# A change to a kernel

A Trainium2 kernel in raw Bass. Each change is traced through the code before it is run; then its result is given, and at the end why.

## The inputs

The reference program's inputs, by name, type and shape:

~~~text
x: float32 [4, 512, 128]
ctx_1024: float32 [4, 32, 128]
mask_BxS2_bk0: bool [4, 32]
mask_BxSxS2_if1: int32 [4, 512, 32]
g_xattn: float32 [4]
g_ffn: float32 [4]
L0_xattn_Wq: float32 [128, 128]
L0_xattn_bq: float32 [128]
L0_xattn_Wk: float32 [128, 128]
L0_xattn_bk: float32 [128]
L0_xattn_Wv: float32 [128, 128]
L0_xattn_bv: float32 [128]
L0_xattn_Wo: float32 [128, 128]
L0_xattn_bo: float32 [128]
L0_ffn_weight: float32 [128, 128]
L0_ffn_bias: float32 [128]
L0_ffn_delta_w: float32 [128, 4]
L0_ffn_delta_act: float32 [1]
L1_xattn_Wq: float32 [128, 128]
L1_xattn_bq: float32 [128]
L1_xattn_Wk: float32 [128, 128]
L1_xattn_bk: float32 [128]
L1_xattn_Wv: float32 [128, 128]
L1_xattn_bv: float32 [128]
L1_xattn_Wo: float32 [128, 128]
L1_xattn_bo: float32 [128]
L1_ffn_Wr: float32 [128, 8]
L1_ffn_br: float32 [8]
L1_ffn_W1: float32 [8, 128, 512]
L1_ffn_b1: float32 [8, 512]
L1_ffn_g1: float32 [8, 512]
L1_ffn_be1: float32 [8, 512]
L1_ffn_W2: float32 [8, 512, 128]
L1_ffn_b2: float32 [8, 128]
L1_ffn_g2: float32 [8, 128]
L1_ffn_be2: float32 [8, 128]
L2_xattn_ln1_g: float32 [128]
L2_xattn_ln1_b: float32 [128]
L2_xattn_ln2_g: float32 [128]
L2_xattn_ln2_b: float32 [128]
L2_xattn_Wq: float32 [128, 1024]
L2_xattn_Wkv: float32 [128, 2048]
L2_xattn_Wo: float32 [1024, 128]
L2_ffn_w_ln1: float32 [128]
L2_ffn_Wq: float32 [128, 1024]
L2_ffn_Wkva: float32 [128, 48]
L2_ffn_Wkvb: float32 [16, 512]
L2_ffn_Wo: float32 [1024, 128]
L2_ffn_w_ln2: float32 [128]
L2_ffn_Wgate: float32 [128, 8]
L2_ffn_expert_bias: float32 [8]
L2_ffn_Wg: float32 [8, 128, 64]
L2_ffn_Wu: float32 [8, 128, 64]
L2_ffn_Wd: float32 [8, 64, 128]
L2_ffn_sWg: float32 [1, 128, 64]
L2_ffn_sWu: float32 [1, 128, 64]
L2_ffn_sWd: float32 [1, 64, 128]
L3_xattn_rms_scale: float32 [128]
L3_xattn_q_w: float32 [4, 128, 32]
L3_xattn_kv_w: float32 [2, 1, 128, 32]
L3_xattn_out_w: float32 [4, 32, 128]
L3_ffn_gate_w: float32 [64, 128]
L3_ffn_gate_bias: float32 [64]
L3_ffn_eg_w: float32 [64, 64, 128]
L3_ffn_eu_w: float32 [64, 64, 128]
L3_ffn_ed_w: float32 [64, 128, 64]
L3_ffn_sg_w: float32 [128, 128]
L3_ffn_su_w: float32 [128, 128]
L3_ffn_sd_w: float32 [128, 128]
~~~

## The kernel

This version passes the check below. Parts that the changes do not touch are left out, as marked.

~~~python
import concourse.bass as bass
from concourse import mybir
from collections import namedtuple
from contextlib import ExitStack
import numpy as np
FP32 = mybir.dt.float32
BF16 = mybir.dt.bfloat16
I32 = mybir.dt.int32
ALU = mybir.AluOpType
ACT = mybir.ActivationFunctionType
AX = mybir.AxisListType
P = 128
B, S, D = 4, 512, 128
T = S // P
K = 32
# ... lines 16 to 19 left out
H1, HD1 = 16, 8
H2, HD2 = 16, 64
PAIRS = H2 * HD2 // P
# ... lines 23 to 35 left out
def record(**fields):
    return namedtuple("Record", fields)(**fields)
def flamingo_kernel(nc, a, at, early_at, out):
    with ExitStack() as ctx:
        sem_sets = ({}, {})
        def sems(parity, *names):
            for n in names:
                if n not in sem_sets[parity]:
                    sem_sets[parity][n] = ctx.enter_context(nc.semaphore(f"{n}_{'even' if parity == 0 else 'odd'}"))
            return record(**{n: sem_sets[parity][n] for n in names})
        def clear_set(sp, parity):
            for q in sem_sets[parity].values():
# ... lines 48 to 53 left out
        def bank(i, n=1):
            return psum[:, 512 * i:512 * (i + n)]
        def chained(eng, sem, start=0):
            count = [start]
            def link(instruction):
                count[0] += 1
                instruction.then_inc(sem, 1)
                eng.wait_ge(sem, count[0])
# ... lines 62 to 74 left out
        region_a = sb("region_a", [P, 5 * H2 * HD2 + PAIRS * NK2])
        region_b = sb("region_b", [P, PAIRS * S])
        region_c = sb("region_c", [P, T * H2 * HD2])
# ... lines 78 to 84 left out
        hmask1, hmask3 = resident("hmask1", H1), resident("hmask3", H3)
# ... lines 86 to 95 left out
        wq2, wkv2, wo2 = resident("wq2", H2 * HD2), resident("wkv2", 2 * H2 * HD2), resident("wo2", PAIRS, D)
# ... lines 97 to 106 left out
        mq2, mqt2 = early("mq2", H2, HD2), early("mqt2", 4, D)
# ... lines 108 to 122 left out
        mqa = sb("mqa", [P, H2, 64])
        mqb = sb("mqb", [P, H2, 64])
# ... lines 125 to 149 left out
        kblk1 = sb("kblk1", [P, H1, K])
# ... lines 151 to 163 left out
        qt = part(region_b, 0, [P, S])
        big = part(region_c, 0, [P, T, 512])
        probs = part(region_c, T * 512, [P, T, 512])
        pt = sb("pt", [P, 2, 512])
        red = sb("red", [P, T * H1])
        red2 = sb("red2", [P, T * H1])
        qtt = part(region_b, 0, [P, PAIRS, S])
        ktt = part(region_a, 5 * H2 * HD2, [P, PAIRS, NK2])
        kvt = sb("kvt", [P, NK2])
        vtok = part(region_a, 0, [P, 5, H2 * HD2])
        aot = part(region_c, 0, [P, PAIRS, S])
        mask1 = part(pt[:, 0, :], 0, [P, T, K]).bitcast(I32)
        psb = sb("psb", [P, 3, NK2])
        ptb = sb("ptb", [P, 2, 5, P])
        nmax = sb("nmax", [P, T * H2])
        psum_of = sb("psum_of", [P, T * H2])
        rinv = sb("rinv", [P, T * H2])
        latv = sb("latv", [P, T, 2 * LAT])
        qpad = sb("qpad", [P, 2, S])
# ... lines 183 to 199 left out
        gate_t = pt[0:E8, 0, :]
        def over(ap, axis, shape):
            return ap.unsqueeze(axis).broadcast_to(shape)
        def fp4_quantise(link, xb, groups, exp2_d, work, amax, scale):
            n = xb.shape[1]
            wide = [P, n, 32]
            w = record(a=work[0], b=work[1])
            link(nc.vector.tensor_reduce(amax, xb, AX.X, ALU.max, apply_absolute_value=True))
# ... lines 208 to 211 left out
            link(nc.vector.reciprocal(amax, scale))
            link(nc.vector.tensor_tensor(w.a, xb, over(amax, 2, wide), ALU.mult))
# ... lines 214 to 216 left out
            link(nc.vector.tensor_tensor(w.a, w.a, w.b, ALU.add))
            link(nc.vector.tensor_tensor(w.a, w.a, w.b, ALU.subtract))
            return nc.vector.tensor_tensor(w.a, w.a, over(scale, 2, wide), ALU.mult)
        b1_parts = part(region_c, 2048, [E8, 3, F1 // 2]).bitcast(BF16)
        w2_gained = nc.dram_tensor("w2_gained", (P, E8 * FC, D), FP32, kind="Internal").ap()
        s = sems(0, "zeroed", "loaded", "act", "dve", "pool", "pe", "rows", "wq_ready", "w2_scaled")
        big_r = big[:, 0, 0:P].rearrange("p (g k) -> p g k", k=32)
        big_r2 = big[:, 1, 0:P].rearrange("p (g k) -> p g k", k=32)
        with nc.Block() as block:
# ... lines 226 to 228 left out
            def _(sp):
                sp.dma_start(region_b[:, :], a["early"]).then_inc(s.loaded, 16)
                for j in range(6):
                    lo, hi = third * j, (third * (j + 1) if j < 5 else a["weights"].shape[1])
                    sp.dma_start(weights[:, lo:hi], a["weights"][:, lo:hi]).then_inc(s.loaded, 16)
# ... lines 234 to 243 left out
            def _(act):
# ... lines 245 to 256 left out
                link(nc.scalar.activation(mqa[:, :, 32:48],
                                          bank(0)[:, 0:256].rearrange("p (h l) -> p h l", l=LAT),
                                          ACT.Copy, scale=rtmp[:, 0:1]))
                act.wait_ge(s.pe, 2)
                link(nc.scalar.activation(mvo[:, :, :], bank(1).rearrange("p (c d) -> p c d", c=4),
                                          ACT.Copy))
                act.wait_ge(s.wq_ready, 2)
                link(nc.scalar.activation(wqt0[:, :], bank(2)[:, 0:P], ACT.Copy))
# ... lines 265 to 305 left out
            def _(dve):
# ... lines 307 to 311 left out
                nc.vector.memset(qpad[:, :, :], 0.0)
# ... lines 313 to 317 left out
                link(fp4_quantise(link, fw0[:, :, :], 4, exp2_w[:, :], (big_r, big_r2), red[:, 0:4], red2[:, 0:4]))
                nc.vector.tensor_scalar(scale3[:, :], rs3[:, :], 1.0, None, ALU.add).then_inc(s.wq_ready, 1)
# ... lines 320 to 342 left out
                nc.vector.tensor_tensor(bias2[:, :], psum[:, 4 * 512:6 * 512], b2, ALU.add)
                nc.vector.tensor_tensor(w2[:, :, :], w2[:, :, :], over(g1[:, :], 2, [P, E8 * FC, D]),
# ... lines 345 to 351 left out
        NORM = ("stat", "mv", "rstd", "xn", "xt", "xnt")
# ... lines 353 to 358 left out
        def norm_rstd(pool, s, second_eps=None):
            pool.wait_ge(s.mv, T)
            link = chained(pool, s.rstd)
            if second_eps is None:
                link(nc.gpsimd.tensor_scalar(rtmp[:, :], mv[:, :, 1], LN_EPS, None, ALU.add))
                nc.gpsimd.tensor_tensor(rstd[:, :], rtmp[:, :], neg_half[:, :], ALU.pow).then_inc(s.rstd, 1)
                return
            link(nc.gpsimd.tensor_scalar(rtmp[:, :], mv[:, :, 1], 1.0 + second_eps, second_eps * LN_EPS,
                                         ALU.mult, ALU.add))
            nc.gpsimd.tensor_tensor(rstd2[:, :], rtmp[:, :], neg_half[:, :], ALU.pow).then_inc(s.rstd, 1)
        def norm_apply(dve, s, steps, scale, dst, sem):
            dve.wait_ge(s.rstd, steps)
            for t in range(T):
                nc.vector.tensor_scalar(dst[:, t, :], x[:, t, :], mv[:, t, 0:1], scale[:, t:t + 1],
                                        ALU.subtract, ALU.mult).then_inc(sem, 1)
        def transpose_tokens(pe, s, src, dst):
            for t in range(T):
# ... lines 376 to 382 stand in the diff
            if stage in (None, 0):
# ... lines 384 to 394 stand in the diff
        def top2_vector(dve, link, s, logits, bias):
            l8, e8, c8 = lg[:, :, 0:8], lge[:, :, 0:8], comb[:, :, 0:8]
            wide = [P, T, 8]
            link(nc.vector.tensor_tensor(l8, logits, over(bias[:, :], 1, wide), ALU.add))
            for t in range(T):
                mm = nc.vector.max(m8[:, t, :], lg[:, t, 0:8])
            link(mm)
            nc.vector.tensor_tensor(e8, l8, m8[:, :, 0:1].broadcast_to(wide), ALU.subtract).then_inc(s.gshift, 1)
            link(nc.vector.tensor_tensor(c8, l8, m8[:, :, 1:2].broadcast_to(wide), ALU.is_ge))
            dve.wait_ge(s.gexp, 1)
            link(nc.vector.tensor_tensor(c8, c8, e8, ALU.mult))
            link(nc.vector.tensor_reduce(gsum[:, :], c8, AX.X, ALU.add))
            link(nc.vector.reciprocal(gsum[:, :], gsum[:, :]))
            nc.vector.tensor_tensor(c8, c8, over(gsum[:, :], 2, wide), ALU.mult).then_inc(s.comb, 1)
# ... lines 409 to 415 stand in the diff
        f2 = sems(1, *NORM, "pq", "cosm", "sinm", "rot", "lat", "latv", "vq", "s", "mx", "ex", "tp", "pev", "cev", "o", "ri", "on", "qp", "pn", "y", "y1")
        e2 = sems(0, *NORM, "logits", "gshift", "gexp", "comb", "g", "silu", "hu", "hc", "ht", "hts", "y", "dve", "x")
        a3 = sems(1, *NORM, "q", "cosm", "sinm", "qt", "sc", "shifted", "exp", "p", "pt", "pts", "y", "dve")
        e3 = sems(0, *NORM, "logits", "sig", "comb", "g", "silu", "hu", "hc", "ht", "hts", "y", "dve", "x", "stored")
        def context_block(b):
            s = c0
            with nc.Block() as block:
                @block.sync
                def _(sp):
                    clear_set(sp, 0)
# ... lines 426 to 458 left out
                def _(act):
# ... lines 460 to 464 left out
                    nc.scalar.activation(ctx_nt[:, :], bank(3)[:, 0:K], ACT.Copy).then_inc(s.cact, 1)
# ... lines 466 to 468 left out
                    nc.scalar.activation(vt3[:, :], bank(6)[:, 0:K], ACT.Copy).then_inc(s.cact, 1)
                    act.wait_ge(s.vo, 2)
                    nc.scalar.activation(vo1[:, :, :], bank(2).rearrange("p (c d) -> p c d", c=4), ACT.Copy)
                    act.wait_ge(s.vo, 3)
                    nc.scalar.activation(vo3[:, :], bank(4)[:, 0:P], ACT.Copy).then_inc(s.cact, 1)
                @block.gpsimd
                def _(pool):
# ... lines 476 to 478 left out
                    link(nc.gpsimd.tensor_tensor(hr[0:K, 0, 0:1], hr[0:K, 0, 0:1], mv[0:K, 0, 1:2], ALU.add))
                    link(nc.gpsimd.tensor_scalar(hr[0:K, 0, 0:1], hr[0:K, 0, 0:1], 1e-6, None, ALU.add))
                    link(nc.gpsimd.tensor_scalar(hr[0:K, 0, 1:2], mv[0:K, 0, 1:2], LN_EPS, None, ALU.add))
                    link(nc.gpsimd.tensor_tensor(hr[0:K, 1, 0:2], hr[0:K, 0, 0:2], neg_half[0:K, 0:2], ALU.pow))
                    pool.wait_ge(s.kv, 4)
                    for dst, src in ((kblk1, kt1), (vblk1, vt1)):
                        nc.gpsimd.tensor_tensor(dst[:, :, :], over(src[:, :], 1, [P, H1, K]),
                                                over(hmask1[:, :], 2, [P, H1, K]), ALU.mult).then_inc(s.blk, 1)
                    pool.wait_ge(s.cact, 2)
                    pool.wait_ge(s.kvx, 1)
                    for dst, src in ((kblk3, kt3[:, 0, :]), (vblk3, vt3[:, :])):
                        nc.gpsimd.tensor_tensor(dst[:, :, :], over(src, 1, [P, H3, K]),
                                                over(hmask3[:, :], 2, [P, H3, K]), ALU.mult).then_inc(s.blk, 1)
                @block.vector
                def _(dve):
# ... lines 494 to 498 left out
                    for cap, fill in ((cap0, ATTN_FILL), (cap3, GEMMA_FILL)):
                        link(nc.vector.tensor_copy(cap[:, :], mask0[:, :]))
                        link(nc.vector.tensor_scalar(captmp[:, 0, :], cap[:, :], -fill, fill, ALU.mult, ALU.add))
                        link(nc.vector.scalar_tensor_tensor(out=cap[:, :], in0=cap[:, :], scalar=BIG,
                                                            in1=captmp[:, 0, :], op0=ALU.mult, op1=ALU.add))
                    link(nc.vector.tensor_scalar(cap1[:, :, :], mask1[:, :, :], 0.0, None, ALU.not_equal))
                    link(nc.vector.tensor_scalar(captmp[:, :, :], cap1[:, :, :], -ATTN_FILL, ATTN_FILL, ALU.mult, ALU.add))
                    link(nc.vector.scalar_tensor_tensor(out=cap1[:, :, :], in0=cap1[:, :, :], scalar=BIG,
                                                        in1=captmp[:, :, :], op0=ALU.mult, op1=ALU.add))
# ... lines 508 to 512 left out
                    nc.vector.tensor_tensor(vo0[:, :], bank(1)[0:K, 0:D], bo0[0:K, :], ALU.add)
# ... lines 514 to 516 left out
                    nc.vector.tensor_tensor(kt3[:, 0, :], kt3[:, 0, :], kt3[:, 1, :], ALU.add).then_inc(s.kvx, 1)
        def small_attention(s, layer, rstd_eps, heads, scale):
            width = heads * K
            cap = cap0 if layer == 0 else cap3
            g = T * heads
            with nc.Block() as block:
# ... lines 523 to 533 left out
                def _(dve):
# ... lines 535 to 537 left out
                    if layer == 3:
                        dve.wait_ge(s.q, 2)
                        nc.vector.tensor_tensor(qt[:, :], bank(1), cosq3[:, :], ALU.mult).then_inc(s.cosm, 1)
                        nc.vector.tensor_tensor(pt[:, 0, :], bank(2), sinq3[:, :], ALU.mult).then_inc(s.cosm, 1)
                        dve.wait_ge(s.cosm, 2)
                        nc.vector.tensor_tensor(qt[:, :], qt[:, :], pt[:, 0, :], ALU.add).then_inc(s.qt, 1)
                    dve.wait_ge(s.sc, 1)
                    softmax_vector(dve, link, s, bank(3)[:, 0:T * width].rearrange("p (g k) -> p g k", k=K),
                                   over(cap[:, :], 1, [P, g, K]), g)
                    dve.wait_ge(s.y, 1)
                    nc.vector.scalar_tensor_tensor(out=x[:, :, :], in0=bank(5).rearrange("p (t d) -> p t d", t=T),
                                                   scalar=gate[:, 0, layer:layer + 1], in1=x[:, :, :],
                                                   op0=ALU.mult, op1=ALU.add)
                @block.scalar
                def _(act):
                    act.wait_ge(s.xt, 1)
                    nc.scalar.activation(xnt[:, :], bank(0), ACT.Copy).then_inc(s.xnt, 1)
                    if layer == 0:
                        act.wait_ge(s.q, 1)
                        nc.scalar.activation(qt[:, :], bank(1), ACT.Identity, bias=wq0s[:, 0:1],
                                             scale=scale).then_inc(s.qt, 1)
                    softmax_exp(act, s, g)
                    act.wait_ge(s.pt, 1)
                    nc.scalar.activation(pt[0:width, 0, :], bank(4)[0:width, :], ACT.Copy).then_inc(s.pts, 1)
                @block.tensor
                def _(pe):
# ... lines 564 to 571 left out
                    pe.wait_ge(s.qt, 1)
                    keys = kt0[:, :] if layer == 0 else kblk3[:, :, :].rearrange("p h k -> p (h k)")
                    for t in range(T):
                        mm = nc.tensor.matmul(bank(3)[:, width * t:width * (t + 1)], qt[:, P * t:P * (t + 1)],
                                              keys, start=True, stop=True)
                    mm.then_inc(s.sc, 1)
                    pe.wait_ge(s.p, 1)
                    for t in range(T):
                        mm = nc.tensor.transpose(bank(4)[0:width, P * t:P * (t + 1)],
                                                 probs[:, 0, width * t:width * (t + 1)], ident[:, :])
                    mm.then_inc(s.pt, 1)
                    pe.wait_ge(s.pts, 1)
                    vo = vo0 if layer == 0 else vo3
                    for t in range(T):
                        mm = nc.tensor.matmul(bank(5)[:, P * t:P * (t + 1)], pt[0:width, 0, P * t:P * (t + 1)],
                                              vo[:, :], start=True, stop=True)
                    mm.then_inc(s.y, 1)
        def fp4_block():
            s = f0
            with nc.Block() as block:
# ... lines 592 to 598 left out
                def _(dve):
# ... lines 600 to 606 left out
                    fp4_quantise(link, blocks_of, 16, exp2_a[:, 0:1].broadcast_to([P, 16]), (q, tmp),
                                 red[:, 0:16], red2[:, 0:16]).then_inc(s.xn, T)
                    dve.wait_ge(s.y, 1)
                    link(nc.vector.tensor_tensor(acc[:, :, :], bank(1).rearrange("p (t d) -> p t d", t=T),
                                                 over(fb0[:, :], 1, [P, T, D]), ALU.add))
                    nc.vector.scalar_tensor_tensor(out=x[:, :, :], in0=acc[:, :, :], scalar=gate[:, 1, 0:1],
                                                   in1=x[:, :, :], op0=ALU.mult, op1=ALU.add)
                @block.scalar
                def _(act):
                    act.wait_ge(s.xt, 1)
                    nc.scalar.activation(xnt[:, :], bank(0), ACT.Copy).then_inc(s.xnt, 1)
                @block.tensor
                def _(pe):
                    transpose_tokens(pe, s, xn, bank(0))
                    pe.wait_ge(s.xnt, 1)
                    for t in range(T):
                        mm = nc.tensor.matmul(bank(1)[:, P * t:P * (t + 1)], xnt[:, P * t:P * (t + 1)], wqt0[:, :],
                                              start=True, stop=True)
# ... lines 625 to 630 stand in the diff
                    clear_set(sp, 1)
# ... lines 632 to 637 stand in the diff
                    norm_stats(dve, s, x)
                    norm_apply(dve, s, 2, rstd, xn, s.xn)
# ... lines 640 to 649 stand in the diff
                    nc.vector.scalar_tensor_tensor(out=x[:, :, :], in0=acc[:, :, :], scalar=gate[:, 0, 1:2],
                                                   in1=x[:, :, :], op0=ALU.mult, op1=ALU.add)
                @block.scalar
                def _(act):
                    act.wait_ge(s.xt, 1)
                    nc.scalar.activation(xnt[:, :], bank(0), ACT.Copy).then_inc(s.xnt, 1)
                    act.wait_ge(s.q, 1)
                    nc.scalar.activation(qt[:, :], bank(1), ACT.Identity, bias=bq1s[:, 0:1],
                                         scale=float(HD1) ** -0.5).then_inc(s.qt, 1)
                    def copy(t):
                        act.wait_ge(s.pt, t + 1)
                        if t >= 2:
                            act.wait_ge(s.y, t - 1)
                        nc.scalar.activation(pt[:, t % 2, :], bank(4 + t % 2), ACT.Copy).then_inc(s.pts, 1)
                    for t in range(T):
                        softmax_exp(act, s, H1, t)
                        if t >= 1:
                            copy(t - 1)
                    copy(T - 1)
                @block.tensor
                def _(pe):
                    transpose_tokens(pe, s, xn, bank(0))
                    pe.wait_ge(s.xnt, 1)
# ... lines 673 to 700 stand in the diff
            with nc.Block() as block:
                @block.sync
                def _(sp):
                    clear_set(sp, 0)
                    sp.wait_ge(experts_1, 32)
                @block.gpsimd
                def _(pool):
                    norm_rstd(pool, s)
                    link = chained(pool, s.pool)
                    def hidden(i):
                        pool.wait_ge(s.hmv, i + 1)
                        link(nc.gpsimd.tensor_scalar(hr[:, i % 2, 0:1], hmv[:, i % 2, 1:2], LN_EPS, None, ALU.add))
# ... lines 713 to 716 left out
                    def rows_scale(e):
                        pool.wait_ge(s.ymv, T * (e + 1))
                        link(nc.gpsimd.tensor_scalar(rtmp[:, :], mv[:, :, 1], LN_EPS, None, ALU.add))
                        link(nc.gpsimd.tensor_tensor(rtmp[:, :], rtmp[:, :], neg_half[:, :], ALU.pow))
                        nc.gpsimd.tensor_tensor(rstd2[:, :], rtmp[:, :], comb[:, :, e], ALU.mult).then_inc(s.yrstd, 1)
                    def rows_gain(e):
                        pool.wait_ge(s.yn, T * (e + 1))
                        y = ysb[:, e % 2, :, :]
                        nc.gpsimd.tensor_tensor(y, y, over(g2[:, D * e:D * e + D], 1, [P, T, D]),
                                                ALU.mult).then_inc(s.ygain, 1)
                    def rows_add(e):
# ... lines 728 to 730 left out
                        nc.gpsimd.tensor_tensor(acc[:, :, :], acc[:, :, :], ysb[:, e % 2, :, :],
                                                ALU.add).then_inc(s.acc, 1)
                    for i in range(n_items + 7):
                        if i < n_items:
                            hidden(i)
                        for lag, stage in ((4, rows_scale), (5, rows_gain), (6, rows_add)):
                            if i >= T + lag and (i - lag) % T == 0:
                                stage((i - lag) // T - 1)
                @block.scalar
                def _(act):
                    act.wait_ge(s.xt, 1)
                    nc.scalar.activation(xnt[:, :], bank(0), ACT.Copy).then_inc(s.xnt, 1)
# ... lines 743 to 749 left out
                    def copy_hidden(i):
# ... lines 751 to 753 left out
                        nc.scalar.activation(htb[:, i % 2, :], bank(3 + i % 2), ACT.Copy).then_inc(s.hts, 1)
# ... lines 755 to 759 left out
                    for i in range(n_items + 4):
                        if i == 2:
                            act.wait_ge(s.gt, 1)
                            nc.scalar.activation(gate_t, bank(7)[0:E8, :], ACT.Copy).then_inc(s.gts, 1)
# ... lines 764 to 770 left out
                def _(dve):
# ... lines 772 to 787 left out
                    def rows_bias(e):
# ... lines 789 to 791 left out
                        nc.vector.tensor_tensor(ysb[:, e % 2, :, :], bank(5 + e % 2).rearrange("p (t d) -> p t d", t=T),
                                                over(bias2[:, D * e:D * e + D], 1, [P, T, D]), ALU.add).then_inc(s.yb, 1)
# ... lines 794 to 807 left out
                    for i in range(n_items + 6):
# ... lines 809 to 815 left out
                        for lag, stage in ((3, rows_bias), (4, rows_stats), (5, rows_norm)):
                            if i >= T + lag and (i - lag) % T == 0:
                                stage((i - lag) // T - 1)
                    dve.wait_ge(s.acc, E8)
                    nc.vector.scalar_tensor_tensor(out=x[:, :, :], in0=acc[:, :, :], scalar=gate[:, 1, 1:2],
                                                   in1=x[:, :, :], op0=ALU.mult, op1=ALU.add)
                @block.tensor
                def _(pe):
# ... lines 824 to 847 left out
                    def turn(i):
                        pe.wait_ge(s.hn, i + 1)
                        if i >= 2:
                            pe.wait_ge(s.hts, i - 1)
                        for c in range(FC):
                            mm = nc.tensor.transpose(bank(3 + i % 2)[:, P * c:P * (c + 1)],
                                                     hn[:, i % 2, P * c:P * (c + 1)], ident[:, :])
                        mm.then_inc(s.ht, 1)
# ... lines 856 to 867 left out
                    for i in range(n_items + 3):
# ... lines 869 to 872 left out
                        if 2 <= i <= n_items + 1:
                            turn(i - 2)
                        if i >= 3:
                            down(i - 3)
        def attend(s, spec):
            n_items = H2 * T
            per = P // spec.vw
            groups = H2 // per
            def s_bank(i):
                return psum[:, 1024 * (i % 2):1024 * (i % 2) + 1024]
            def t_bank(i):
                return bank(4 + i % 2)
            o_bank, c_bank = bank(6), bank(7)
            def keys(i):
                return spec.keys(i % T)
# ... lines 888 to 899 stand in the diff
                def scores(i):
                    h, t, n = i // T, i % T, keys(i)
                    if i >= 2:
                        pe.wait_ge(s.ex, i - 1)
                    if t == 0:
                        pe.wait_ge(s.qp, h + 1)
                    q = qpad[:, h % 2, P * t:P * (t + 1)]
                    mm = nc.tensor.matmul(s_bank(i)[:, 0:min(n, 512)], q, spec.kt(h, 0, min(n, 512)),
                                          start=True, stop=True)
                    if spec.causal:
                        mm = nc.tensor.matmul(s_bank(i)[:, n - P:n], ident_h[:, :], causal_h[:, :],
                                              start=False, stop=True, skip_group_check=True)
                    if n > 512:
                        mm = nc.tensor.matmul(s_bank(i)[:, 512:n], q, spec.kt(h, 512, n), start=True, stop=True)
                    mm.then_inc(s.s, 1)
                def turn(i):
                    pe.wait_ge(s.pn, i + 1)
                    if i >= 2:
                        pe.wait_ge(s.pev, i - 1)
                    for k in range(min(keys(i), 512) // P):
                        mm = nc.tensor.transpose(t_bank(i)[:, P * k:P * (k + 1)], psb[:, i % 3, P * k:P * (k + 1)],
                                                 ident[:, :])
                    if keys(i) > 512:
                        if i >= 1:
                            pe.wait_ge(s.cev, i)
                        mm = nc.tensor.transpose(c_bank[0:K, 0:P], psb[:, i % 3, 512:512 + K], ident[:, :])
                    mm.then_inc(s.tp, 1)
                def values(i):
                    h, t = i // T, i % T
                    pe.wait_ge(s.pev, i + 1)
                    if keys(i) > 512:
                        pe.wait_ge(s.cev, i + 1)
                    if i % (per * T) == 0 and i > 0:
                        pe.wait_ge(s.on, i // (per * T))
                    if i == 0:
                        spec.values_ready(pe)
                    lo = spec.vw * (h % per)
                    n_k = (keys(i) + P - 1) // P
                    for k in range(n_k):
                        mm = nc.tensor.matmul(o_bank[lo:lo + spec.vw, P * t:P * (t + 1)], spec.v(h, k),
                                              ptb[:, i % 2, k, :], start=(k == 0), stop=(k == n_k - 1))
                    mm.then_inc(s.o, 1)
                for i in range(n_items + 3):
                    if i < n_items:
                        scores(i)
                    if 2 <= i < n_items + 2:
                        turn(i - 2)
                    if i >= 3:
                        values(i - 3)
# ... lines 949 to 954 left out
            def vector(dve):
                def row_max(i):
                    dve.wait_ge(s.s, i + 1)
                    nc.vector.tensor_reduce(nmax[:, i:i + 1], s_bank(i)[:, 0:keys(i)], AX.X, ALU.max,
                                            negate=True).then_inc(s.mx, 1)
                def normalise(i):
                    dve.wait_ge(s.ex, i + 1)
                    nc.vector.reciprocal(rinv[:, i:i + 1], psum_of[:, i:i + 1]).then_inc(s.ri, 1)
# ... lines 963 to 977 left out
            def scalar(act):
                def exps(i):
                    n = keys(i)
                    act.wait_ge(s.mx, i + 1)
                    if i >= 3:
                        act.wait_ge(s.tp, i - 2)
                    nc.scalar.activation(psb[:, i % 3, 0:n], s_bank(i)[:, 0:n], ACT.Exp, bias=nmax[:, i:i + 1],
                                         accum_out=psum_of[:, i:i + 1]).then_inc(s.ex, 1)
                def copy_tiles(i):
# ... lines 987 to 989 left out
                        act.wait_ge(s.o, i - 1)
                    nc.scalar.activation(ptb[:, i % 2, 0:n // P, :], t_bank(i)[:, 0:n].rearrange("p (k q) -> p k q", q=P),
                                         ACT.Copy).then_inc(s.pev, 1)
                def copy_heads(i):
                    act.wait_ge(s.o, i + 1)
                    nc.scalar.activation(aot[:, i // (per * T), :], o_bank, ACT.Copy).then_inc(s.on, 1)
                for i in range(n_items + 3):
                    if i < n_items:
                        exps(i)
                    if 2 <= i < n_items + 2:
# ... lines 1000 to 1006 stand in the diff
            @block.vector
            def _(dve):
                nc.vector.tensor_copy(ident_h[:, :], ident[:, :])
                nc.vector.tensor_copy(causal_h[:, :], causal[:, :])
        def attention_2():
            s = a2
            spec = record(
                vw=HD2, causal=False, wo=wo2,
                keys=lambda t: NK2,
                kt=lambda h, lo, hi: ktt[:, h // 2, lo:hi],
                v=lambda h, k: vtok[:, k, HD2 * h:HD2 * (h + 1)],
                queries_ready=lambda pool, h: pool.wait_ge(s.ev_act, h // 2 + 1),
                values_ready=lambda pe: pe.wait_ge(s.vq, 10))
            heads = attend(s, spec)
            jobs = []
            for c in range(PAIRS):
                jobs.append(("q", c, 0, S))
                jobs.append(("k", c, 0, S))
            jobs_kc = PAIRS
            with nc.Block() as block:
# ... lines 1027 to 1030 left out
                def _(pool):
# ... lines 1032 to 1035 left out
                    heads.gpsimd(pool)
                @block.tensor
                def _(pe):
                    transpose_tokens(pe, s, xn, bank(7))
                    pe.wait_ge(s.xnt, 1)
                    for c in range(PAIRS):
# ... lines 1042 to 1044 left out
                    for n, (kind, c, lo, hi) in enumerate(jobs):
                        w = wq2 if kind == "q" else wkv2
                        if n >= 4:
                            pe.wait_ge(s.ev_act, n // 2 - 1) if n % 2 == 0 else pe.wait_ge(s.ev_dve, n // 2)
                        nc.tensor.matmul(bank(n % 4), w[:, P * c:P * (c + 1)], kvt[:, 0:S], start=True,
                                         stop=True).then_inc(s.pq, 1)
                    for n in range(10):
# ... lines 1052 to 1055 left out
                        nc.tensor.matmul(bank(4 + n % 2)[0:rows, :], kvt[:, P * k:P * k + rows],
                                         wkv2[:, H2 * HD2 + 512 * half:H2 * HD2 + 512 * (half + 1)],
                                         start=True, stop=True).then_inc(s.pq, 1)
                    pe.wait_ge(s.ev_act, PAIRS)
                    pe.wait_ge(s.ev_dve, PAIRS + 1)
                    pe.wait_ge(s.vq, 10)
                    heads.tensor(pe)
                @block.scalar
                def _(act):
                    act.wait_ge(s.xt, 1)
                    nc.scalar.activation(kvt[:, 0:S], bank(7), ACT.Identity, bias=lb2[:, 0:1],
                                         scale=lg2[:, 0:1]).then_inc(s.xnt, 1)
                    for c in range(PAIRS):
# ... lines 1069 to 1074 stand in the diff
                        act.wait_ge(s.pq, 2 + 2 * PAIRS + n)
                        if n == 8:
                            act.wait_ge(s.zero, 1)
                        nc.scalar.activation(vtok[0:rows, k, 512 * half:512 * (half + 1)], bank(4 + n % 2)[0:rows, :],
                                             ACT.Copy).then_inc(s.vq, 1)
                    heads.scalar(act)
                @block.vector
                def _(dve):
                    norm_stats(dve, s, x)
                    norm_apply(dve, s, 2, rstd2, xn, s.xn)
                    dve.wait_ge(s.pq, 1)
                    nc.vector.tensor_copy(ktt[:, :, S:NK2], bank(6)[:, 0:K * PAIRS].rearrange("p (c k) -> p c k", k=K)).then_inc(s.ev_dve, 1)
                    for c in range(PAIRS):
                        dve.wait_ge(s.pq, 3 + 2 * c)
                        nc.vector.tensor_copy(ktt[:, c, 0:S], bank((2 * c + 1) % 4)).then_inc(s.ev_dve, 1)
                    heads.vector(dve)
                    dve.wait_ge(s.y, 1)
                    nc.vector.scalar_tensor_tensor(out=x[:, :, :], in0=bank(0).rearrange("p (t d) -> p t d", t=T),
                                                   scalar=gate[:, 0, 2:3], in1=x[:, :, :], op0=ALU.mult, op1=ALU.add)
        def attention_2f():
            s = f2
            spec = record(
                vw=2 * LAT, causal=True, wo=mvo,
                keys=lambda t: P * (t + 1),
                kt=lambda h, lo, hi: ktt[:, 0, lo:hi],
                v=lambda h, k: latv[:, k, :],
                queries_ready=lambda pool, h: pool.wait_ge(s.rot, h // 2 + 2),
                values_ready=lambda pe: pe.wait_ge(s.latv, 1))
            heads = attend(s, spec)
            with nc.Block() as block:
# ... lines 1105 to 1108 left out
                def _(pool):
                    norm_rstd(pool, s, LN_EPS)
                    pool.wait_ge(s.rstd, 2)
                    nc.gpsimd.tensor_scalar(rtmp[:, :], mv[:, :, 1], LN_EPS, None, ALU.add).then_inc(s.rstd, 1)
                    pool.wait_ge(s.rstd, 3)
                    nc.gpsimd.tensor_tensor(rstd[:, :], rtmp[:, :], neg_half[:, :], ALU.pow).then_inc(s.rstd, 1)
                    for n in range(PAIRS + 1):
                        pool.wait_ge(s.sinm, n + 1)
                        pool.wait_ge(s.cosm, n + 1)
                        dst = ktt[:, 0, 0:S] if n == 0 else qtt[:, n - 1, :]
                        nc.gpsimd.tensor_tensor(dst, dst, pt[:, n % 2, :], ALU.add).then_inc(s.rot, 1)
                    pool.wait_ge(s.rot, PAIRS + 1)
                    heads.gpsimd(pool)
                @block.tensor
                def _(pe):
                    transpose_tokens(pe, s, xn, bank(7))
                    pe.wait_ge(s.xnt, 1)
                    for n in range(PAIRS + 1):
                        if n >= 2:
                            pe.wait_ge(s.cosm, n - 1)
                            pe.wait_ge(s.sinm, n - 1)
                        wa, wb = (mka, mkb) if n == 0 else (mqa, mqb)
                        c = max(n - 1, 0)
                        for j, w in enumerate((wa, wb)):
                            mm = nc.tensor.matmul(bank(2 * (n % 2) + j), w[:, 2 * c:2 * c + 2, :].rearrange("p h k -> p (h k)"),
                                                  xnt[:, :], start=True, stop=True)
                        mm.then_inc(s.pq, 1)
                    for t in range(T):
# ... lines 1137 to 1143 stand in the diff
                    act.wait_ge(s.xt, 1)
                    nc.scalar.activation(xnt[:, :], bank(7), ACT.Copy).then_inc(s.xnt, 1)
# ... lines 1146 to 1151 stand in the diff
                    norm_stats(dve, s, x)
                    norm_apply(dve, s, 2, rstd2, xn, s.xn)
                    for n in range(PAIRS + 1):
                        dve.wait_ge(s.pq, n + 1)
                        dst = ktt[:, 0, 0:S] if n == 0 else qtt[:, n - 1, :]
                        if n >= 2:
                            dve.wait_ge(s.rot, n - 1)
                        nc.vector.tensor_tensor(dst, bank(2 * (n % 2)), cos2[:, :], ALU.mult).then_inc(s.cosm, 1)
                        nc.vector.tensor_tensor(pt[:, n % 2, :], bank(2 * (n % 2) + 1), sin2[:, :], ALU.mult).then_inc(s.sinm, 1)
                    heads.vector(dve)
                    dve.wait_ge(s.rstd, 4)
# ... lines 1163 to 1167 left out
                    nc.vector.tensor_tensor(y1[:, :, :], xn[:, :, :], bank(0).rearrange("p (t d) -> p t d", t=T),
                                            ALU.add).then_inc(s.y1, 1)
                    dve.wait_ge(s.y1, T + 1)
                    nc.vector.scalar_tensor_tensor(out=x[:, :, :], in0=y1[:, :, :], scalar=gate[:, 1, 2:3],
                                                   in1=x[:, :, :], op0=ALU.mult, op1=ALU.add)
        def swiglu_items(s, items, layer):
            n_items = len(items)
            def tensor(pe):
# ... lines 1176 to 1186 left out
                def turn(i):
                    it = items[i]
                    pe.wait_ge(s.hc, i + 1)
                    if i >= 2:
                        pe.wait_ge(s.hts, i - 1)
                    for c in range((it.w + P - 1) // P):
                        w = min(P, it.w - P * c)
                        mm = nc.tensor.transpose(bank(4 + i % 2)[0:w, P * c:P * (c + 1)],
                                                 hn[:, i % 2, P * c:P * c + w], ident[:, :])
                    mm.then_inc(s.ht, 1)
# ... lines 1197 to 1205 left out
                for i in range(n_items + 3):
                    if i < n_items:
                        up(i)
                    if 2 <= i <= n_items + 1:
                        turn(i - 2)
                    if i >= 3:
                        down(i - 3)
            def scalar(act):
# ... lines 1214 to 1219 left out
                def copy(i):
# ... lines 1221 to 1226 left out
                    nc.scalar.activation(htb[0:rows, i % 2, 0:cols], bank(4 + i % 2)[0:rows, 0:cols],
                                         ACT.Copy).then_inc(s.hts, 1)
# ... lines 1229 to 1246 left out
            def gpsimd(pool):
                for i, it in enumerate(items):
# ... lines 1249 to 1257 left out
                    nc.gpsimd.tensor_tensor(hn[:, i % 2, :].rearrange("p (e k) -> p e k", k=64),
                                            ysb[:, i % 2, :, :].rearrange("p t (e k) -> p (t e) k", k=64),
                                            over(it.gate, 2, [P, n_e, 64]), ALU.mult).then_inc(s.hc, 1)
            return record(tensor=tensor, vector=vector, scalar=scalar, gpsimd=gpsimd)
        def moe_2():
            s = e2
            items = []
            for t in range(T):
                items.append(record(t=t, shared=True, w=64, up=(sgu2[:, :, :].rearrange("p a k -> p (a k)"),),
                                             down=[sd2[:, :]], first=True, last=False, gate=None))
                items.append(record(t=t, shared=False, w=512, gate=comb[:, t, 0:8],
# ... lines 1269 to 1271 left out
            with nc.Block() as block:
# ... lines 1273 to 1277 left out
                def _(pool):
# ... lines 1279 to 1281 left out
                    link(nc.gpsimd.tensor_tensor(rtmp[:, :], rtmp[:, :], mv[:, :, 1], ALU.add))
                    link(nc.gpsimd.tensor_scalar(rtmp[:, :], rtmp[:, :], LN_EPS, None, ALU.add))
# ... lines 1284 to 1286 left out
                def _(dve):
# ... lines 1288 to 1297 left out
                    nc.vector.scalar_tensor_tensor(out=x[:, :, :], in0=bank(7).rearrange("p (t d) -> p t d", t=T),
                                                   scalar=gate[:, 1, 2:3], in1=x[:, :, :], op0=ALU.mult, op1=ALU.add)
                @block.scalar
                def _(act):
                    act.wait_ge(s.xt, 1)
                    nc.scalar.activation(xnt[:, :], bank(7), ACT.Copy).then_inc(s.xnt, 1)
# ... lines 1304 to 1315 left out
        def moe_3(b):
            s = e3
            items = []
            for t in range(T):
                items.append(record(t=t, shared=True, w=SH3, up=(sgu3[:, :, :].rearrange("p a k -> p (a k)"),),
                                             down=[sd3[:, :]], first=True, last=False, gate=None))
                for c in range(CH3):
                    items.append(record(t=t, shared=False, w=512, gate=comb[:, t, 8 * c:8 * c + 8],
# ... lines 1324 to 1327 left out
            with nc.Block() as block:
# ... lines 1329 to 1333 left out
                def _(dve):
# ... lines 1335 to 1338 left out
                    link(nc.vector.tensor_tensor(lg[:, :, :], lge[:, :, :], over(gb3[:, :], 1, [P, T, E3]), ALU.add))
                    link(nc.vector.tensor_reduce(gmask[:, :, :], lg[:, :, :].rearrange("p t (g k) -> p t g k", k=GRP),
                                                 AX.X, ALU.max))
# ... lines 1342 to 1346 left out
                    link(nc.vector.tensor_tensor(lg[:, :, :].rearrange("p t (g k) -> p (t g) k", k=GRP),
                                                 lg[:, :, :].rearrange("p t (g k) -> p (t g) k", k=GRP),
                                                 over(gmask[:, :, :].rearrange("p t g -> p (t g)"), 2, [P, T * 8, GRP]),
# ... lines 1350 to 1356 left out
                    link(nc.vector.tensor_reduce(gsum[:, :], comb[:, :, :], AX.X, ALU.add))
                    link(nc.vector.tensor_scalar(gsum[:, :], gsum[:, :], 1e-8, None, ALU.add))
                    link(nc.vector.reciprocal(gsum[:, :], gsum[:, :]))
                    nc.vector.tensor_tensor(comb[:, :, :], comb[:, :, :], over(gsum[:, :], 2, [P, T, E3]),
# ... lines 1361 to 1363 left out
                    nc.vector.scalar_tensor_tensor(out=x[:, :, :], in0=bank(7).rearrange("p (t d) -> p t d", t=T),
                                                   scalar=gate[:, 1, 3:4], in1=x[:, :, :], op0=ALU.mult,
                                                   op1=ALU.add).then_inc(s.x, 1)
                @block.scalar
                def _(act):
                    act.wait_ge(s.xt, 1)
                    nc.scalar.activation(xnt[:, :], bank(7), ACT.Copy).then_inc(s.xnt, 1)
# ... lines 1371 to 1404 left out
def kernel(**inputs):
# ... lines 1406 to 1437 left out
    weights, at = packed({
# ... lines 1439 to 1443 left out
        "hmask1": (rows[:, None] // HD1 == np.arange(H1)[None, :]).astype(f32),
# ... lines 1445 to 1456 left out
        "wq2": l2["xattn_Wq"], "wkv2": l2["xattn_Wkv"], "wo2": l2["xattn_Wo"].reshape(PAIRS, P, D).transpose(1, 0, 2),
# ... lines 1458 to 1475 left out
    }, PAIRS * S)
# ... lines 1477 to 1495 left out
~~~

## The check

Each version is built for the chip and then run in the instruction-level simulator with its race detector on. The run must end, and the outputs must be finite and agree with the reference within bounds. A version can fail by a data race, a semaphore race, a deadlock, NaN or inf, wrong values, a read of memory that it has not written, or a refusal by the build. The simulator fills memory that was never written with NaN and refuses most reads of bytes that still belong to an earlier tile.

## Change 1, to the kernel above

~~~diff
--- before.py
+++ after.py
@@ -376,7 +376,7 @@
                 pe.wait_ge(s.xn, t + 1)
                 mm = nc.tensor.transpose(dst[:, P * t:P * (t + 1)], src[:, t, :], ident[:, :])
             mm.then_inc(s.xt, 1)
-        def softmax_vector(dve, link, s, psum_view, cap, g, j=0, stage=None):
+        def softmax_vector(dve, link, s, psum_view, cap, g, j=0, stage=None, done=None):
             sc = big[:, j, 0:g * K].rearrange("p (g k) -> p g k", k=K)
             ex = probs[:, j, 0:g * K].rearrange("p (g k) -> p g k", k=K)
             mx, rs = red[:, g * j:g * j + g], red2[:, g * j:g * j + g]
@@ -384,11 +384,15 @@
                 link(nc.vector.tensor_tensor(sc, psum_view, cap, ALU.min))
                 link(nc.vector.tensor_reduce(mx, sc, AX.X, ALU.max))
                 nc.vector.tensor_tensor(sc, sc, over(mx, 2, [P, g, K]), ALU.subtract).then_inc(s.shifted, 1)
+            if stage == 2:
+                dve.wait_ge(s.exp, j + 1)
+                link(nc.vector.tensor_reduce(mx, ex, AX.X, ALU.add))
+                nc.vector.reciprocal(rs, mx).then_inc(s.rsum, 1)
             if stage in (None, 1):
                 dve.wait_ge(s.exp, j + 1)
                 link(nc.vector.tensor_reduce(mx, ex, AX.X, ALU.add))
                 link(nc.vector.reciprocal(rs, mx))
-                nc.vector.tensor_tensor(ex, ex, over(rs, 2, [P, g, K]), ALU.mult).then_inc(s.p, 1)
+                nc.vector.tensor_tensor(ex, ex, over(rs, 2, [P, g, K]), ALU.mult).then_inc(done or s.p, 1)
         def softmax_exp(act, s, g, j=0):
             act.wait_ge(s.shifted, j + 1)
             nc.scalar.activation(probs[:, j, 0:g * K], big[:, j, 0:g * K], ACT.Exp).then_inc(s.exp, 1)
@@ -409,7 +413,7 @@
         c0 = sems(1, "loaded", "proj", "kv", "blk", "vo", "cstat", "cn", "ct", "cact", "cdve", "cpool", "cap", "capchain", "kvx")
         a0 = sems(0, *NORM, "q", "qt", "sc", "shifted", "exp", "p", "pt", "pts", "y", "dve")
         f0 = sems(1, *NORM, "quant", "dve", "y")
-        a1 = sems(0, *NORM, "q", "qt", "sc", "shifted", "exp", "p", "pt", "pts", "y", "dve")
+        a1 = sems(0, *NORM, "rsum", "p_last", "q", "qt", "sc", "shifted", "exp", "p", "pt", "pts", "y", "dve")
         f1 = sems(1, *NORM, "ygain", "logits", "gshift", "gexp", "comb", "gt", "gts", "h", "relu", "hstat", "hmv", "hrstd",
                   "hn", "ht", "hts", "y", "yb", "yrelu", "ystat", "ymv", "yrstd", "yn", "yg", "acc", "be", "dve", "pool")
         a2 = sems(0, *NORM, "pq", "ev_act", "ev_dve", "vq", "s", "mx", "ex", "tp", "pev", "cev", "o", "ri", "on", "qp", "pn", "zero", "y")
@@ -625,6 +629,8 @@
                     mm.then_inc(s.y, 1)
         def attention_1():
             s = a1
+            def sc_bank(t):
+                return bank((2, 3, 7, 0)[t])
             with nc.Block() as block:
                 @block.sync
                 def _(sp):
@@ -632,6 +638,11 @@
                 @block.gpsimd
                 def _(pool):
                     norm_rstd(pool, s)
+                    for t in range(T - 1):
+                        pool.wait_ge(s.rsum, t + 1)
+                        ex = probs[:, t, :].rearrange("p (g k) -> p g k", k=K)
+                        nc.gpsimd.tensor_tensor(ex, ex, over(red2[:, H1 * t:H1 * (t + 1)], 2, [P, H1, K]),
+                                                ALU.mult).then_inc(s.p, 1)
                 @block.vector
                 def _(dve):
                     link = chained(dve, s.dve)
@@ -640,10 +651,12 @@
                     for step in range(T + 1):
                         if step < T:
                             dve.wait_ge(s.sc, step + 1)
-                            softmax_vector(dve, link, s, bank(2 + step % 2).rearrange("p (g k) -> p g k", k=K),
+                            softmax_vector(dve, link, s, sc_bank(step).rearrange("p (g k) -> p g k", k=K),
                                            over(cap1[:, step, :], 1, [P, H1, K]), H1, step, 0)
-                        if step >= 1:
-                            softmax_vector(dve, link, s, None, None, H1, step - 1, 1)
+                        if 1 <= step < T:
+                            softmax_vector(dve, link, s, None, None, H1, step - 1, 2)
+                        if step == T:
+                            softmax_vector(dve, link, s, None, None, H1, step - 1, 1, s.p_last)
                     dve.wait_ge(s.y, T)
                     link(nc.vector.tensor_tensor(acc[:, :, :], bank(6).rearrange("p (t d) -> p t d", t=T),
                                                  over(bo1[:, :], 1, [P, T, D]), ALU.add))
@@ -673,28 +686,33 @@
                     nc.tensor.matmul(bank(1), wq1[:, :], xnt[:, :], start=True, stop=True).then_inc(s.q, 1)
                     pe.wait_ge(s.qt, 1)
                     def scores(t):
-                        if t >= 2:
-                            pe.wait_ge(s.shifted, t - 1)
-                        nc.tensor.matmul(bank(2 + t % 2), qt[:, P * t:P * (t + 1)],
+                        nc.tensor.matmul(sc_bank(t), qt[:, P * t:P * (t + 1)],
                                          kblk1[:, :, :].rearrange("p h k -> p (h k)"), start=True,
                                          stop=True).then_inc(s.sc, 1)
-                    scores(0)
-                    scores(1)
-                    for t in range(T):
-                        pe.wait_ge(s.p, t + 1)
+                    def turn(t):
+                        if t < T - 1:
+                            pe.wait_ge(s.p, t + 1)
+                        else:
+                            pe.wait_ge(s.p_last, 1)
                         if t >= 2:
                             pe.wait_ge(s.pts, t - 1)
                         for c in range(4):
                             mm = nc.tensor.transpose(bank(4 + t % 2)[:, P * c:P * (c + 1)],
                                                      probs[:, t, P * c:P * (c + 1)], ident[:, :])
                         mm.then_inc(s.pt, 1)
-                        if t + 2 < T:
-                            scores(t + 2)
+                    def values(t):
                         pe.wait_ge(s.pts, t + 1)
                         for c in range(4):
                             mm = nc.tensor.matmul(bank(6)[:, P * t:P * (t + 1)], pt[:, t % 2, P * c:P * (c + 1)],
                                                   vo1[:, c, :], start=(c == 0), stop=(c == 3))
                         mm.then_inc(s.y, 1)
+                    for t in range(T):
+                        scores(t)
+                    for t in range(T + 1):
+                        if t < T:
+                            turn(t)
+                        if t >= 1:
+                            values(t - 1)
         def moe_1():
             s = f1
             n_items = E8 * T
@@ -888,12 +906,10 @@
             def group_end(i):
                 return (i + 1) % (per * T) == 0
             def gpsimd(pool):
-                for h in range(H2):
+                for h in range(2, H2):
                     spec.queries_ready(pool, h)
-                    if h >= 1:
-                        pool.wait_ge(s.qp, h)
-                    if h >= 2:
-                        pool.wait_ge(s.s, T * (h - 1))
+                    pool.wait_ge(s.qp, h)
+                    pool.wait_ge(s.s, T * (h - 1))
                     lo = 64 * (h % 2)
                     nc.gpsimd.tensor_copy(qpad[lo:lo + 64, h % 2, :], qtt[lo:lo + 64, h // 2, :]).then_inc(s.qp, 1)
             def tensor(pe):
@@ -1000,7 +1016,11 @@
                         copy_tiles(i - 2)
                     if i >= 3 and group_end(i - 3):
                         copy_heads(i - 3)
-            return record(tensor=tensor, vector=vector, scalar=scalar, gpsimd=gpsimd)
+            def first_queries(act):
+                for h in range(2):
+                    lo = 64 * h
+                    nc.scalar.activation(qpad[lo:lo + 64, h, :], qtt[lo:lo + 64, 0, :], ACT.Copy).then_inc(s.qp, 1)
+            return record(tensor=tensor, vector=vector, scalar=scalar, gpsimd=gpsimd, first_queries=first_queries)
         ident_h = sb("ident_h", [P, P], BF16)
         causal_h = sb("causal_h", [P, P], BF16)
         with nc.Block() as block:
@@ -1069,6 +1089,9 @@
                         act.wait_ge(s.pq, 2 + 2 * c)
                         nc.scalar.activation(qtt[:, c, :], bank((2 * c) % 4), ACT.Copy,
                                              scale=float(HD2) ** -0.5).then_inc(s.ev_act, 1)
+                        if c == 1:
+                            act.wait_ge(s.ev_act, 1)
+                            heads.first_queries(act)
                     for n in range(10):
                         k, half = n // 2, n % 2
                         rows = P if k < 4 else K
@@ -1137,7 +1160,8 @@
                         mm = nc.tensor.matmul(bank(6)[:, LAT * t:LAT * (t + 1)], xnt[:, P * t:P * (t + 1)],
                                               mka[:, 0, 32:48], start=True, stop=True)
                     mm.then_inc(s.lat, 1)
-                    pe.wait_ge(s.rot, PAIRS + 1)
+                    pe.wait_ge(s.cosm, PAIRS + 1)
+                    pe.wait_ge(s.sinm, PAIRS + 1)
                     heads.tensor(pe)
                 @block.scalar
                 def _(act):
@@ -1146,6 +1170,8 @@
                     act.wait_ge(s.lat, 1)
                     nc.scalar.activation(latv[:, :, 0:LAT], bank(6)[:, 0:LAT * T].rearrange("p (t l) -> p t l", l=LAT),
                                          ACT.Copy).then_inc(s.latv, 1)
+                    act.wait_ge(s.rot, 2)
+                    heads.first_queries(act)
                     heads.scalar(act)
                 @block.vector
                 def _(dve):
~~~

### Trace

1. The hunks in order.
 - `softmax_vector`: gains `done` and a stage 2 (sum, reciprocal, `s.rsum`). Stage 1 now increments `done or s.p`.
 - `a1`: gains `rsum` and `p_last` in set 0.
 - `attention_1`, first part: `sc_bank(t)` maps t to banks 2, 3, 7, 0.
 - `attention_1`, Pool: scales `probs[:, t, :]` by `red2` for t = 0..2 and increments `s.p`.
 - `attention_1`, Vector: stage 2 for j = 0..2, stage 1 with `p_last` for j = 3.
 - `attention_1`, PE: four scores first, then `turn` and `values` skewed by one trip.
 - `attend`, Pool: heads start at 2; `first_queries` on ACT writes `qpad` slots 0 and 1 and increments `s.qp`.
 - `attention_2`: ACT calls `first_queries` at c == 1.
 - `attention_2f`: PE waits on `cosm` and `sinm` in place of `rot`; ACT waits `rot` 2, then calls `first_queries`.

2. Do the other callers of `softmax_vector` change? `small_attention` passes neither `stage` nor `done`, so stage is None. The stage-2 body is skipped, `s.rsum` is never looked up on `a0`, and `done or s.p` gives `s.p`. In `attention_1` the last call passes `s.p_last`, a semaphore handle, which counts as true unless its class says otherwise. That closes the helper. The names added to set 0 are created with the other tables before the blocks. Set 0 has about 55 names and set 1 a similar order of size, below the 256 on the core, of which some are reserved.

3. `attention_1` score banks. `scores(t)` has lost `pe.wait_ge(s.shifted, t - 1)`. That wait kept bank `2 + t % 2` from being overwritten before Vector read it. Now t = 0, 1, 2, 3 write banks 2, 3, 7, 0, each once.
 Is bank 0 free at t = 3? It held the transposed xn, read by `nc.scalar.activation(xnt[:, :], bank(0), ACT.Copy).then_inc(s.xnt, 1)`. PE passes `pe.wait_ge(s.xnt, 1)` before the q matmul, so the ACT read has finished. Bank 1 holds q, banks 4 and 5 the probability transposes, bank 6 the output; bank 7 has no other use in this block. Vector reads `sc_bank(step)` after `s.sc >= step + 1`, and PE writes that bank no more. The PSUM collision rule per bank and quadrant is therefore kept.

4. Vector chain.
 - Step 0: stage 0 of j = 0, giving `shifted` 1.
 - Step 1: stage 0 of j = 1, then stage 2 of j = 0: wait `exp` 1, linked reduce into `red[:, 0:16]`, reciprocal into `red2[:, 0:16]`, `rsum` 1.
 - Step 3: stage 0 of j = 3, stage 2 of j = 2, `rsum` 3.
 - Step 4: stage 1 of j = 3, `p_last` 1.

 Does the reduce overwrite `mx` while the subtract still reads it? The subtract increments `shifted`; `softmax_exp` waits on that and increments `exp`; Vector waits on `exp`. That closes it. The stage-2 reciprocal is not linked, but the next Vector instruction works on another j: other columns of `red`, `red2` and `big`.

5. Pool multiply. For t = 0, 1, 2 it waits `rsum >= t + 1`. It reads `red2[:, 16t:16t+16]`, written by the signalled reciprocal, and `probs[:, t, :]`, written by ACT.
 Is the ACT write ordered before it? Vector waited `s.exp, j + 1` before the reduce, and the reduce is linked before the reciprocal. So both the ACT write and the Vector read of `ex` precede the in-place Pool write. Shapes are 512 = 16 × 32 on both sides. All operands are in SBUF, so GpSimd's lack of PSUM access does not matter. The three instructions touch different t, and each core owns its partitions. `rstd` is not involved.

6. PE skew. The order is scores 0..3, turn 0, turn 1, values 0, turn 2, values 1, turn 3, values 2, values 3.
 - turn(0) waits `p` 1, turn(1) `p` 2, turn(2) `p` 3 and `pts` 1, turn(3) `p_last` 1 and `pts` 2.
 - `s.p` now reaches only 3, and nothing here waits for 4.

 ACT runs exp 0, exp 1, copy 0, exp 2, copy 1, exp 3, copy 2, copy 3. Is there a cycle? copy(0) needs turn(0), Pool t = 0, `rsum` 1, and so exp 0 and `sc` 2; all are earlier. copy(1) needs `p` 2, from Vector step 2, which needs exp 1. copy(2) needs `pt` 3 and `y` 1. turn(2) needs `rsum` 3 from step 3, which needs exp 2; values(0) needs `pts` 1. copy(3) needs `p_last`, which needs exp 3, issued before copy 2, and `y` 2 from values(1), issued before turn(3). No cycle.
 Reuse: copy(2) rewrites `pt[:, 0]` after `y` 1, so values(0) has read it. turn(2) rewrites bank 4 after `pts` 1. values(t) still runs its four c matmuls as one uninterrupted group in bank 6, so the bank-wide clear by `first_mm` which the Trainium skill's PSUM page describes strikes only finished groups. `acc` is written after `y` 4, when every probability tile has been consumed.

7. `first_queries`. For h = 0 it copies `qtt[0:64, 0, :]` into `qpad[0:64, 0, :]`; for h = 1, `qtt[64:128, 0, :]` into `qpad[64:128, 1, :]`. The removed Pool trips gave the same placement with `lo = 64 * (h % 2)` and `h // 2 = 0`. Start partitions 0 and 64 with 64 rows use dim 0 alone, which is legal on ACT.
 `s.qp` now has two incrementing engines. Can a wait be met by the wrong one? Pool h = 2 waits `qp >= 2`; only the two ACT copies can have reached that. Pool then makes it 3, and h = 3 waits 3. The PE waits 1 and 2 are met by ACT copies in queue order (ACT is strict FIFO); 3 and above by Pool. Each value therefore has one source.
 Slot reuse: Pool h = 2 waits `s.s >= 4`, so all four score trips of head 0 have read slot 0; h = 3 waits 8.

8. `attention_2`. At c == 1 ACT has issued the evictions of c = 0 and c = 1, then waits `ev_act >= 1`. Can c = 1 meet that value before c = 0? Both increments sit on ACT, whose queue is strict FIFO, so the first unit is c = 0's, which wrote `qtt[:, 0, :]`. `first_queries` waits on nothing else, so it cannot block PE, which needs `ev_act` up to 8 from the same loop. PE reaches `scores(0)` after `ev_act` 8 and `qp` 1. The other readers of `qpad` lie in other blocks.

9. `attention_2f`, PE waits. The `rot >= 9` wait covered three things.
 - Banks 0 to 3: the last projections n = 7 (banks 2, 3) and n = 8 (banks 0, 1) are read by the Vector multiplies that increment `cosm` and `sinm`. Waiting for 9 of each covers both.
 - `ktt[:, 0]`, which Pool completes at n = 0: is it still ordered before scores? scores(0) waits `qp` 1; that increment comes from ACT after `act.wait_ge(s.rot, 2)`, so n = 0 and n = 1 are complete. That closes `ktt` and `qtt[:, 0]`.
 - Later `qtt` slices reach PE only through Pool, which waits `rot` 9 before `heads.gpsimd`.

 Pool may still be adding for n = 2..8 while scores and exps run. It touches `qtt` and `pt`; the early heads touch `qpad`, `ktt`, `psb`, `ptb`, `latv` and later `aot` in region_c. `qtt` is in region_b and `pt` is separate, so nothing overlaps.

10. Deadlock in `attention_2f`: ACT waits `lat` 1, which PE issues after projection n = 8. That needs `cosm` and `sinm` 7, and Vector needs `rot` from Pool; none of these wait on ACT beyond `xnt`. PE's new waits need Vector n = 8, which needs `rot` 7. Pool then waits `qp` 2 from ACT, which needs `lat` 1 and `rot` 2. No cycle. Bank 6 passes from the `latv` read to `values(0)` through `spec.values_ready`, which waits `latv` 1.

11. Weighing. No fault was found. The riskiest new access is the PE read of `ktt` after the `rot` wait is gone; it closes through `act.wait_ge(s.rot, 2)` and `.then_inc(s.qp, 1)`. Second is `s.qp` shared by two engines, closed by `pool.wait_ge(s.qp, h)`. The remaining doubt lies in the left-out lines. The forecast is that it passes.

Verdict before the run: it passes the check (chance of passing: 88 in 100).

### Result

The version passed the check.

## Why change 1 passed

A near version failed with a semaphore race:

~~~text
SemaphoreRace: DVE (I-943) increments semaphore 136:p_even from 3 to 4 and is not ordered after PE (I-1005)'s wait for it >= 3, which can be met by Pool (I-882) (incremented it to 3) and also by this update: on hardware the wait may pass after either.
~~~

From that version to this one:

~~~diff
--- before.py
+++ after.py
@@ -377,5 +377,5 @@
                 mm = nc.tensor.transpose(dst[:, P * t:P * (t + 1)], src[:, t, :], ident[:, :])
             mm.then_inc(s.xt, 1)
-        def softmax_vector(dve, link, s, psum_view, cap, g, j=0, stage=None):
+        def softmax_vector(dve, link, s, psum_view, cap, g, j=0, stage=None, done=None):
             sc = big[:, j, 0:g * K].rearrange("p (g k) -> p g k", k=K)
             ex = probs[:, j, 0:g * K].rearrange("p (g k) -> p g k", k=K)
@@ -393,5 +393,5 @@
                 link(nc.vector.tensor_reduce(mx, ex, AX.X, ALU.add))
                 link(nc.vector.reciprocal(rs, mx))
-                nc.vector.tensor_tensor(ex, ex, over(rs, 2, [P, g, K]), ALU.mult).then_inc(s.p, 1)
+                nc.vector.tensor_tensor(ex, ex, over(rs, 2, [P, g, K]), ALU.mult).then_inc(done or s.p, 1)
         def softmax_exp(act, s, g, j=0):
             act.wait_ge(s.shifted, j + 1)
@@ -414,5 +414,5 @@
         a0 = sems(0, *NORM, "q", "qt", "sc", "shifted", "exp", "p", "pt", "pts", "y", "dve")
         f0 = sems(1, *NORM, "quant", "dve", "y")
-        a1 = sems(0, *NORM, "rsum", "q", "qt", "sc", "shifted", "exp", "p", "pt", "pts", "y", "dve")
+        a1 = sems(0, *NORM, "rsum", "p_last", "q", "qt", "sc", "shifted", "exp", "p", "pt", "pts", "y", "dve")
         f1 = sems(1, *NORM, "ygain", "logits", "gshift", "gexp", "comb", "gt", "gts", "h", "relu", "hstat", "hmv", "hrstd",
                   "hn", "ht", "hts", "y", "yb", "yrelu", "ystat", "ymv", "yrstd", "yn", "yg", "acc", "be", "dve", "pool")
@@ -657,5 +657,5 @@
                             softmax_vector(dve, link, s, None, None, H1, step - 1, 2)
                         if step == T:
-                            softmax_vector(dve, link, s, None, None, H1, step - 1, 1)
+                            softmax_vector(dve, link, s, None, None, H1, step - 1, 1, s.p_last)
                     dve.wait_ge(s.y, T)
                     link(nc.vector.tensor_tensor(acc[:, :, :], bank(6).rearrange("p (t d) -> p t d", t=T),
@@ -691,5 +691,8 @@
                                          stop=True).then_inc(s.sc, 1)
                     def turn(t):
-                        pe.wait_ge(s.p, t + 1)
+                        if t < T - 1:
+                            pe.wait_ge(s.p, t + 1)
+                        else:
+                            pe.wait_ge(s.p_last, 1)
                         if t >= 2:
                             pe.wait_ge(s.pts, t - 1)
~~~

The place most likely to break is the count on `s.p` once Pool normalises `probs` for t = 0..2 and Vector for t = 3. In this version Vector's last multiply goes through `.then_inc(done or s.p, 1)` with `s.p_last`, and PE's last turn takes `pe.wait_ge(s.p_last, 1)`. So `s.p` has one incrementing engine in this block, Pool, and reaches 3.

The near version's last call passed no `done`, so Vector incremented `s.p` too, and PE waited `s.p, t + 1` for every t. The message shows the effect: DVE takes `p_even` from 3 to 4 and is not ordered after PE's wait for 3, which Pool's third increment meets. Vector's t = 3 multiply needs only `s.exp` 4 and its own reduce and reciprocal, nothing from Pool's t = 2 multiply. It can count first, and PE can then transpose `probs[:, 2, :]` before Pool has scaled it.

The rule behind the message: an increment by another engine that could also meet a wait must be ordered after that wait or after the increments that the wait counts. The shared `s.qp` keeps it: `pool.wait_ge(s.qp, h)` lets Pool add only once the count has reached h, so its add cannot be what meets PE's wait for h or less; `pool.wait_ge(s.s, T * (h - 1))` also puts it after PE's waits for h - 1 and less.

On a chip. No chip run of this version is shown, and a pass in the simulator leaves that open.

The trace in hindsight. The forecast was right. Steps 2 and 6 carry the deciding place: step 2 follows `done or s.p` to `s.p_last`, and step 6 notes that `s.p` "now reaches only 3", but neither says why a split was needed. Step 7 closes the other shared count, `s.qp`, through Pool's waits.

Step 9 is false in "Pool may still be adding for n = 2..8 while scores and exps run": PE must first pass `cosm` 9 and `sinm` 9, and Vector's n = 8 product waits `s.rot, n - 1`, 7, so only n = 7 and n = 8 can remain.

The result settles the doubt about left-out lines for this checker.

When part of a loop's work moves to a second engine that increments the same semaphore, check that each increment is ordered, for every earlier wait it could also meet, after that wait or after the increments that the wait counts; otherwise add a wait that orders it so, or give it a semaphore of its own, as here.
